# A change to a kernel

A Trainium2 kernel in raw Bass for eight cores. Each change is traced through the code before it is run; then its result is given, and at the end why.

## The inputs

The reference program's inputs, by name, type and shape, before any split over the cores:

~~~text
L0_attn_x: float32 [4, 1024, 128]
L0_attn_Wq: float32 [128, 128]
L0_attn_Wk: float32 [128, 128]
L0_attn_Wv: float32 [128, 128]
L0_attn_Wo: float32 [128, 128]
L0_attn_bo: float32 [128]
L0_attn_rel_emb: float32 [17]
L0_ffn_W_in: float32 [128, 128]
L0_ffn_b_in: float32 [128]
L0_ffn_W_gate: float32 [128, 8]
L0_ffn_b_gate: float32 [8]
L0_ffn_W1: float32 [8, 128, 512]
L0_ffn_b1: float32 [8, 512]
L0_ffn_W2: float32 [8, 512, 128]
L0_ffn_b2: float32 [8, 128]
L0_ffn_W_out: float32 [128, 128]
L0_ffn_b_out: float32 [128]
~~~

## The kernel

This version passes the check below. Parts that the changes do not touch are left out, as marked.

~~~python
from contextlib import ExitStack
from itertools import islice
import concourse.bass as bass
from concourse import mybir
F32 = mybir.dt.float32
BF16 = mybir.dt.bfloat16
I32 = mybir.dt.int32
ALU = mybir.AluOpType
ACT = mybir.ActivationFunctionType
AXX = mybir.AxisListType.X
P = 128
CORES = 8
BATCH = 4
SEQ = 1024
TILES = SEQ // P
QS = TILES // 2
CHUNK = 512
TPC = CHUNK // P
EXPERTS = 8
HID = 512
HT = HID // P
PIECES = 4
EPP = EXPERTS // PIECES
LOW_ROWS = 32
PAIR = LOW_ROWS + EXPERTS
HEADS = 16
HD = 8
CLIP = 16
GROUPS = HEADS // 4
BAND = 2 * P
EDGE = P - CLIP
LN_EPS = 1e-5
ROOT_GUESS = float(0x5F3759DF)
NEWTON_STEPS = 3
MASKED = -1e30
LOWEST = -3e38
SCALE = float(HD) ** -0.5
def columns(*widths):
    at, out = 0, {}
    for name, n in widths:
# ... lines 41 to 47 stand in the diff
P2, P2_ALL = columns(("bo", P), ("rel", CLIP + 1), ("wv", P),
                     ("wq", GROUPS * P), ("wk", GROUPS * P), ("wo", GROUPS * P))
def consts(padded):
    import numpy as np
    c = np.zeros((P, K1_ALL), np.float32)
    p = np.arange(P)
    r = p % 32
    c[:, K1["ident"]] = np.eye(P)
    c[p, K1["shift"].start + 160 + p] = 1.0
# ... lines 57 to 62 stand in the diff
    c[:, K1["kbias"]] = 1.0 * ((r >= 24) & (r <= 26))[:, None]
    c[:, K1["pad"]] = 1.0 if padded else 0.0
    c[:, K1["order"]] = EXPERTS - np.arange(EXPERTS)
    c[p, K1["head"].start + p // 32] = 1.0
    return c
def build(nc, x, k1, p1, p2, w1, w2, out):
    ctx = ExitStack()
    with ctx:
        def sb(name, shape, dt=F32):
            return ctx.enter_context(nc.sbuf_tensor(name, shape, dt))
        def sem(name):
            return ctx.enter_context(nc.semaphore(name))
        PS = ctx.enter_context(nc.psum_tensor("PS", [P, 8, CHUNK], F32))
        bank = [PS[:, i, :] for i in range(8)]
        X = sb("X", [P, TILES, P])
        c1, par1, par2 = sb("c1", [P, K1_ALL]), sb("par1", [P, P1_ALL]), sb("par2", [P, P2_ALL])
        ident, shift, neg, order = (c1[:, K1[n]] for n in ("ident", "shift", "neg", "order"))
        w_in, w_gate, b_in, b_gate, b1 = (par1[:, P1[n]] for n in ("w_in", "w_gate", "b_in", "b_gate", "b1"))
        w_out, b2t, b_out = (par1[:, P1[n]] for n in ("w_out", "b2t", "b_out"))
        bo, rel, wv = (par2[:, P2[n]] for n in ("bo", "rel", "wv"))
        wq, wk = par2[:, P2["wq"]], par2[:, P2["wk"]]
        wo = par2[:, P2["wo"]].rearrange("p (g n) -> p g n", g=GROUPS)
        W_PART = EXPERTS * HID
        weights = sb("weights", [P, 4, W_PART], BF16)
        w1_hi, w1_lo = (weights[:, k, :].rearrange("p (e h) -> p e h", e=EXPERTS) for k in (0, 1))
        w2_hi, w2_lo = (weights[:, k, :].rearrange("p (e t d) -> p e t d", e=EXPERTS, t=HT) for k in (2, 3))
        stage_km = sb("stage_km", [P, 2 * W_PART])
# ... lines 90 to 92 left out
        ident_bf, neg_bf = sb("ident_bf", [P, P], BF16), sb("neg_bf", [P, P], BF16)
        b2o, b2_hi, b2_lo = sb("b2o", [PAIR, P]), sb("b2_hi", [PAIR, P], BF16), sb("b2_lo", [PAIR, P], BF16)
        bn, mv = sb("bn", [P, TILES, 6]), sb("mv", [P, TILES, 2])
        rstd, var_eps, newton = sb("rstd", [P, TILES]), sb("var_eps", [P, TILES]), sb("newton", [P, TILES])
        xn = sb("xn", [P, TILES, P])
        t_hi, t_lo = sb("t_hi", [P, SEQ], BF16), sb("t_lo", [P, SEQ], BF16)
        xnT, h32 = sb("xnT", [P, 2, CHUNK]), sb("h32", [P, 2, CHUNK])
        shared = sb("shared", [P, (EXPERTS + HT) * CHUNK])
        shared_at = [0]
        def part_of_shared(*shape):
            n, names = 1, "abc"[:len(shape)]
            for d in shape:
                n *= d
            first = shared_at[0]
            shared_at[0] += n
            return shared[:, first:first + n].rearrange(f"p ({' '.join(names)}) -> p {' '.join(names)}",
                                                        **dict(zip(names, shape)))
        mid32 = part_of_shared(2, HT, CHUNK)
        mid_hi, mid_lo = sb("mid_hi", [P, 2, HT, CHUNK], BF16), sb("mid_lo", [P, 2, HT, CHUNK], BF16)
        routeT = sb("routeT", [PAIR, CHUNK], BF16)
        route_pair = sb("route_pair", [P, TILES, PAIR], BF16)
        logits, oh1, oh2, rtmp, route = (sb(n, [P, TILES, EXPERTS]) for n in ("logits", "oh1", "oh2", "rtmp", "route"))
        top1, top2, rt1, rt2 = (sb(n, [P, TILES]) for n in ("top1", "top2", "rt1", "rt2"))
        wq_sc = sb("wq_sc", [P, 2, GROUPS * P])
# ... lines 117 to 122 stand in the diff
        QF, QB = sb("QF", [P, GROUPS, CHUNK], BF16), sb("QB", [P, GROUPS, CHUNK], BF16)
        ip_hi = mid_lo[:, 0, 0:3, :]
        low_rows = sb("low_rows", [P, 2, P], BF16)
        PBUF = 3
        pr_hi = sb("pr_hi", [P, PBUF, CHUNK], BF16)
        Kfull = [sb("Kfull", [P, GROUPS, CHUNK], BF16), mid_hi[:, 0, :, :]]
        RING = 4
        shared_at[0] = 0
        T = part_of_shared(RING, 4, BAND)
        cs, turned = part_of_shared(2, CHUNK), part_of_shared(CHUNK)
        mxp = sb("mxp", [P, RING, 4, 3])
        M4 = sb("M4", [P, RING, P], BF16)
        nmax, nmr = sb("nmax", [P, RING, 4]), sb("nmr", [P, RING, 4])
        PT = sb("PT", [P, RING, 4, P])
        rec = sb("rec", [P, 4 * QS])
        ctxn = xnT[:, 1, :]
        s_x = [sem(f"x_loaded{c}") for c in range(2)]
        s_k1, s_p1, s_p2 = sem("constants_loaded"), sem("first_parameters_loaded"), sem("parameters_loaded")
        s_st1 = [sem(f"w1_staged{k}") for k in range(PIECES)]
        s_st2 = [sem(f"w2_staged{k}") for k in range(PIECES)]
        s_hi, s_lo = sem("w1_hi_ready"), sem("w1_lo_ready")
        s_fold, s_hi2, s_lo2 = sem("w2_folded"), sem("w2_hi_ready"), sem("w2_lo_ready")
        s_vc = sem("vector_chain")
        s_bf, s_blank = sem("bf16_constants_ready"), sem("blank_ready")
        s_b2full, s_b2sum, s_b2hi, s_b2 = (sem("b2_" + n) for n in ("folded", "summed", "hi_ready", "ready"))
        s_zero, s_one = sem("zeros_ready"), sem("ones_ready")
        s_scale, s_scaled, s_ahi, s_aw = (sem("attention_" + n) for n in ("scale", "scaled", "hi", "weights_ready"))
# ... lines 150 to 158 left out
        a = {s_: sem("attn_" + s_) for s_ in (
            "xn_ready", "tr_full", "hi_ready", "lo_ready", "x_biased", "pr_full", "pr_hi", "pr_done", "k_ready",
# ... lines 161 to 179 left out
        reader = {3: None, 4: None, 5: None, 6: None, 7: None}
        def wait_bank(pe, b):
            if reader[b] is not None:
                pe.wait_ge(*reader[b])
# ... lines 184 to 189 left out
        def dve_layer_norm(dve, t0, tiles, xn_ready, root_by_pool=False):
# ... lines 191 to 197 left out
            yield from gap(dve, dve.tensor_scalar(var_eps[:, ts], mv[:, ts, 1], LN_EPS, None, ALU.add))
            guess = dve.tensor_scalar(rstd[:].bitcast(I32)[:, ts], var_eps[:].bitcast(I32)[:, ts], -0.5, ROOT_GUESS,
                                      ALU.mult, ALU.add)
# ... lines 201 to 206 left out
            for _ in range(0 if root_by_pool else NEWTON_STEPS):
                yield from gap(dve, dve.scalar_tensor_tensor(out=newton[:, ts], in0=rstd[:, ts], scalar=-0.5, in1=rstd[:, ts],
                                                   op0=ALU.mult, op1=ALU.mult))
                yield from gap(dve, dve.tensor_tensor(newton[:, ts], newton[:, ts], var_eps[:, ts], ALU.mult))
                yield from gap(dve, dve.scalar_tensor_tensor(out=rstd[:, ts], in0=newton[:, ts], scalar=1.5, in1=rstd[:, ts],
                                                   op0=ALU.add, op1=ALU.mult))
            for t in range(t0, t0 + tiles):
                dve.tensor_scalar(xn[:, t, :], X[:, t, :], mv[:, t, 0:1], rstd[:, t:t + 1],
                                  ALU.subtract, ALU.mult).then_inc(xn_ready, 1)
                yield
        def pool_root(pool, t0, tiles):
            ts = slice(t0, t0 + tiles)
            pool.wait_ge(s_guess, 1)
            for step in range(NEWTON_STEPS):
                pool.tensor_tensor(newton[:, ts], rstd[:, ts], rstd[:, ts], ALU.mult).then_inc(s_root_chain, 1)
                pool.wait_ge(s_root_chain, 3 * step + 1)
                pool.tensor_tensor(newton[:, ts], newton[:, ts], var_eps[:, ts], ALU.mult).then_inc(s_root_chain, 1)
                pool.wait_ge(s_root_chain, 3 * step + 2)
                pool.tensor_scalar(newton[:, ts], newton[:, ts], -0.5, 1.5, ALU.mult, ALU.add).then_inc(s_root_chain, 1)
                pool.wait_ge(s_root_chain, 3 * step + 3)
                ins = pool.tensor_tensor(rstd[:, ts], rstd[:, ts], newton[:, ts], ALU.mult)
# ... lines 228 to 230 left out
        def pe_transpose_tiles(pe, b, t0, tiles, xn_ready, seen, tr_full):
            wait_bank(pe, b)
            for k in range(tiles):
                pe.wait_ge(xn_ready, seen + k + 1)
                ins = pe.matmul(bank[b][:, P * k:P * (k + 1)], xn[:, t0 + k, :], ident, start=(k == 0), stop=True,
                                is_transpose=True, skip_group_check=True)
            ins.then_inc(tr_full, 1)
        PIECE = EPP * HID
# ... lines 239 to 241 left out
        def act_w1_hi(act, k):
            act.wait_ge(s_st1[k], 16)
            act.activation(weights[:, 0, piece(k)], stage[:, 0, piece(k)], ACT.Identity).then_inc(s_hi, 1)
        def pool_w1_lo(pool, k):
            pool.wait_ge(s_hi, k + 1)
            for half in range(2):
                cols = slice(k * PIECE + half * PIECE // 2, k * PIECE + (half + 1) * PIECE // 2)
                ins = pool.tensor_tensor(weights[:, 1, cols], stage[:, 0, cols], weights[:, 0, cols], ALU.subtract)
# ... lines 250 to 252 left out
        def pe_fold(pe, e):
# ... lines 254 to 261 left out
            reader[b] = (s_lo2, e + 1)
        def act_fold(act, e):
            act.wait_ge(s_fold, e + 1)
            act.activation(w2_hi[:, e, :, :].rearrange("p t d -> p (t d)"), bank[fold_bank(e)], ACT.Identity,
                           scale=0.5).then_inc(s_hi2, 1)
        def dve_fold(dve, e):
            dve.wait_ge(s_hi2, e + 1)
            dve.scalar_tensor_tensor(out=w2_lo[:, e, :, :].rearrange("p t d -> p (t d)"), in0=bank[fold_bank(e)],
                                     scalar=0.5, in1=w2_hi[:, e, :, :].rearrange("p t d -> p (t d)"),
                                     op0=ALU.mult, op1=ALU.subtract).then_inc(s_lo2, 1)
        B2_BANK = 7
        def pe_fold_bias(pe):
            wait_bank(pe, B2_BANK)
            pe.matmul(bank[B2_BANK][0:PAIR, 0:P], b2t, w_out, start=True, stop=True).then_inc(s_b2full, 1)
            reader[B2_BANK] = (s_b2sum, 1)
        def act_fold_bias(act):
            act.wait_ge(s_b2sum, 1)
            act.activation(b2_hi[:], b2o[:], ACT.Identity, scale=0.5).then_inc(s_b2hi, 1)
        def dve_fold_bias(dve):
            dve.wait_ge(s_b2full, 1)
            dve.tensor_tensor(b2o[:], bank[B2_BANK][0:PAIR, 0:P], b_out[0:PAIR, :], ALU.add).then_inc(s_b2sum, 1)
        def dve_fold_bias_lo(dve):
            dve.wait_ge(s_b2hi, 1)
            dve.scalar_tensor_tensor(out=b2_lo[:], in0=b2o[:], scalar=0.5, in1=b2_hi[:],
                                     op0=ALU.mult, op1=ALU.subtract).then_inc(s_b2, 1)
# ... lines 287 to 314 left out
        def wait_part(engine, n, kind, q, k):
            column = {"hi": 2, "lo": 3}[kind]
# ... lines 317 to 319 left out
        def pe_ffn_transposes(pe, n, c):
# ... lines 321 to 323 left out
            reader[b] = (F[n]["xnT_ready"], c + 1)
        def pe_ffn_hidden(pe, n, c):
# ... lines 326 to 330 left out
            reader[b] = (F[n]["h32_ready"], c + 1)
        def pe_ffn_gate(pe, n, c):
# ... lines 333 to 339 left out
            reader[b] = (F[n]["lg_ready"], c + 1)
        def ffn_pe(pe, n):
            f, CH = F[n], len(CHUNKS[n])
            def route_rows(c):
# ... lines 344 to 352 left out
                reader[7] = (f["rT_ready"], c + 1)
            def bias_sum(c):
# ... lines 355 to 363 left out
                reader[6] = (f["b2_added"], c + 1)
            def up(c, e):
                cols, width = tokens_of(n, c), width_of(n, c)
# ... lines 367 to 371 left out
                for ht in range(HT):
# ... lines 373 to 376 left out
                    pe.matmul(bank[ht][:, 0:width], w_h, t_hi[:, cols], start=True, stop=False)
                    pe.matmul(bank[ht][:, 0:width], w_h, t_lo[:, cols], start=False, stop=False)
                    pe.matmul(bank[ht][:, 0:width], w_l, t_hi[:, cols], start=False, stop=True).then_inc(f["up_full"], 1)
            def down(c, e):
                s, q = e % 2, c * EXPERTS + e
                hi, lo = mid_of(mid_hi, n, q, 0, HT), mid_of(mid_lo, n, q, 0, HT)
# ... lines 383 to 385 left out
                for k, (first, last, _, _) in enumerate(PARTS[n]):
                    wait_part(pe, n, "hi", q, k)
                    wait_part(pe, n, "lo", q, k)
                    for ht in range(first, last):
                        for t in range(CHUNKS[n][c][1]):
                            o, cols = bank[4 + s][:, P * t:P * (t + 1)], slice(P * t, P * (t + 1))
                            m_h, m_l = hi[:, ht, cols], lo[:, ht, cols]
                            pe.matmul(o, m_h, w2_hi[:, e, ht, :], start=(ht == 0 and t == 0), stop=False,
                                      skip_group_check=True)
                            pe.matmul(o, m_h, w2_lo[:, e, ht, :], start=False, stop=False, skip_group_check=True)
                            ins = pe.matmul(o, m_l, w2_hi[:, e, ht, :], start=False, stop=(ht == HT - 1),
                                            skip_group_check=True)
                ins.then_inc(f["dn_full"], 1)
                reader[4 + s] = (f["added"], q + 1)
            if n == 1:
                pe.wait_ge(s_blank, 1)
                pe_blank(pe, BLANKS[0])
                pe.wait_ge(s_k1, 16)
                pe.wait_ge(s_p1, 16)
                pe_ffn_transposes(pe, n, 0)
                pe_ffn_hidden(pe, n, 0)
                pe_blank(pe, BLANKS[1])
                pe_fold(pe, 0)
                pe_ffn_gate(pe, n, 0)
                pe_fold(pe, 1)
                pe_fold_bias(pe)
            for c in range(CH):
                for e in range(EXPERTS):
                    up(c, e)
# ... lines 415 to 422 stand in the diff
                    if n == 1 and c == 0 and e < EXPERTS - 2:
                        pe_fold(pe, e + 2)
                    if (n, c, e) == (1, 1, 3):
                        attn_pe_input(pe, 0)
                    if (n, c, e) == (2, 0, 1):
                        pe_event(pe, "O", LAST_BLOCK)
                    if e == ROUTE_AT[n, c] + 1:
# ... lines 430 to 437 stand in the diff
                attn_pe_project(pe, BEHIND[0])
                for k in range(len(IN_PLACE)):
                    attn_pe_project_in_place(pe, k)
                for i in BEHIND[1:]:
                    attn_pe_project(pe, i)
        def act_ffn_transposed(act, n, c):
            act.wait_ge(F[n]["tr_full"], c + 1)
            act.activation(xnT[:, c, 0:width_of(n, c)], bank[INPUT_BANKS[n, c][0]][:, 0:width_of(n, c)],
                           ACT.Identity).then_inc(F[n]["xnT_ready"], 1)
        def act_ffn_hidden_hi(act, n, c):
            act.wait_ge(F[n]["h32_ready"], c + 1)
            act.activation(t_hi[:, tokens_of(n, c)], h32[:, c, 0:width_of(n, c)],
                           ACT.Identity).then_inc(F[n]["hi_ready"], 1)
        def act_route_exp(act, n, c):
            ts = tiles_of(n, c)
            act.wait_ge(F[n]["rt_d"], c + 1)
            act.activation(rt2[:, ts], rt1[:, ts], ACT.Exp).then_inc(F[n]["rt_e"], 1)
        def ffn_act(act, n):
            f, CH = F[n], len(CHUNKS[n])
            def route_copy(c):
                act.wait_ge(f["rT_full"], c + 1)
                act.activation(routeT[:, 0:width_of(n, c)], bank[7][0:PAIR, 0:width_of(n, c)],
                               ACT.Identity).then_inc(f["rT_ready"], 1)
            if n == 1:
                act.wait_ge(s_k1, 16)
                act.activation(ident_bf[:], ident, ACT.Identity)
                act.activation(neg_bf[:], neg, ACT.Identity).then_inc(s_bf, 1)
# ... lines 465 to 469 left out
            for c in range(CH):
                for e in range(EXPERTS):
# ... lines 472 to 487 left out
                    width = width_of(n, c)
                    for k, (first, last, hi_by, _) in enumerate(PARTS[n]):
                        if q >= UNIT_BUFFERS[n]:
                            wait_part(act, n, "lo", q - UNIT_BUFFERS[n], k)
                        for ht in range(first, last):
                            act.wait_ge(f["up_full"], q * HT + ht + 1)
                            act.activation(units_of(n, c, q, ht, ht + 1)[:, 0, :], bank[ht][:, 0:width], ACT.Relu,
                                           bias=b1[:, HT * e + ht:HT * e + ht + 1]).then_inc(f["mid32_ready"], 1)
                            if n == 1:
                                act.activation(mid_of(mid_hi, n, q, ht, ht + 1)[:, 0, :], bank[ht][:, 0:width], ACT.Relu,
                                               bias=b1[:, HT * e + ht:HT * e + ht + 1]).then_inc(f["hi_act"], 1)
                        if n == 2 and hi_by == "act":
                            act.wait_ge(f["mid32_ready"], q * HT + last)
                            act.activation(mid_of(mid_hi, n, q, first, last), units_of(n, c, q, first, last),
                                           ACT.Identity).then_inc(f["hi_act"], 1)
                        if (n, c, e, k) == (2, 0, 7, 0):
                            act_ffn_hidden_hi(act, n, 1)
                    if (n, c, e) == (1, 0, 0):
                        act_fold_bias(act)
                    if (n, c, e) == (2, 0, 5):
                        act_ffn_transposed(act, 2, 1)
                    if (n, c, e) == (1, 0, 0):
                        act_route_exp(act, 1, 0)
                    if (n, c, e) in ((1, 0, EXPERTS - 1), (2, 1, 1)):
                        act_route_exp(act, n, 1)
# ... lines 513 to 521 stand in the diff
                    attn_act_hi_in_place(act, k)
                for i in BEHIND[1:]:
                    attn_act_project(act, i)
        def dve_ffn_hidden(dve, n, c):
            dve.wait_ge(F[n]["h_full"], c + 1)
            dve.tensor_scalar(h32[:, c, 0:width_of(n, c)], bank[INPUT_BANKS[n, c][1]][:, 0:width_of(n, c)], b_in, None,
                              ALU.add).then_inc(F[n]["h32_ready"], 1)
        def dve_ffn_hidden_lo(dve, n, c):
            cols = tokens_of(n, c)
            dve.wait_ge(F[n]["hi_ready"], c + 1)
            dve.tensor_tensor(t_lo[:, cols], h32[:, c, 0:width_of(n, c)], t_hi[:, cols],
                              ALU.subtract).then_inc(F[n]["lo_ready"], 1)
        def dve_ffn_gate(dve, n, c):
            tiles = CHUNKS[n][c][1]
            dve.wait_ge(F[n]["lg_full"], c + 1)
            dve.tensor_tensor(logits[:, tiles_of(n, c), :],
                              bank[INPUT_BANKS[n, c][2]][:, 0:tiles * EXPERTS].rearrange("p (t e) -> p t e", t=tiles),
                              b_gate.unsqueeze(1).to_broadcast([P, tiles, EXPERTS]),
                              ALU.add).then_inc(F[n]["lg_ready"], 1)
            dve.wait_ge(F[n]["lg_ready"], c + 1)
        def largest(dve, bc, ordb, src, oh, top, tmp):
            yield from gap(dve, dve.tensor_reduce(top, src, AXX, ALU.max))
            yield from gap(dve, dve.tensor_tensor(oh, src, top.unsqueeze(2).to_broadcast(bc), ALU.is_ge))
            yield from gap(dve, dve.tensor_tensor(oh, oh, ordb, ALU.mult))
# ... lines 546 to 548 left out
        def route_weights(dve, n, c):
# ... lines 550 to 555 left out
            yield from gap(dve, dve.scalar_tensor_tensor(out=rm, in0=o1, scalar=LOWEST, in1=lg,
                                                         op0=ALU.mult, op1=ALU.add))
# ... lines 558 to 561 left out
            yield from gap(dve, dve.tensor_scalar(t1, r2, 1.0, None, ALU.add))
            yield from gap(dve, dve.reciprocal(t2, t1))
            yield from gap(dve, dve.tensor_tensor(r2, r2, t2, ALU.mult))
            dve.tensor_tensor(o1, o1, t2.unsqueeze(2).to_broadcast(bc), ALU.mult)
            yield from gap(dve, dve.tensor_tensor(o2, o2, r2.unsqueeze(2).to_broadcast(bc), ALU.mult))
            yield from gap(dve, dve.tensor_tensor(rte, o1, o2, ALU.add))
# ... lines 568 to 572 left out
        def ffn_dve(dve, n):
            f, CH = F[n], len(CHUNKS[n])
            def parts(c, e, between, n_between):
# ... lines 576 to 578 left out
                for k, (first, last, hi_by, lo_by) in enumerate(PARTS[n]):
                    hi, lo = mid_of(mid_hi, n, q, first, last), mid_of(mid_lo, n, q, first, last)
                    units = units_of(n, c, q, first, last)
                    if hi_by == "dve":
                        dve.wait_ge(f["mid32_ready"], q * HT + last)
                        dve.tensor_copy(hi, units).then_inc(f["hi_dve"], 1)
                        advance(between, n_between)
                    if lo_by == "dve":
                        wait_part(dve, n, "hi", q, k)
                        dve.tensor_tensor(lo, units, hi, ALU.subtract).then_inc(f["lo_dve"], 1)
                        advance(between, n_between)
            def add(c, e):
# ... lines 591 to 594 left out
                for k in range(tiles):
                    ins = dve.scalar_tensor_tensor(out=X[:, t0 + k, :], in0=bank[4 + e % 2][:, P * k:P * (k + 1)],
                                                   scalar=route[:, t0 + k, e:e + 1], in1=X[:, t0 + k, :],
                                                   op0=ALU.mult, op1=ALU.add)
                ins.then_inc(f["added"], 1)
            def add_bias(c, e):
# ... lines 601 to 604 left out
                dve.tensor_tensor(Xc, bank[6][:, 0:P * tiles].rearrange("p (t d) -> p t d", t=tiles), Xc,
                                  ALU.add).then_inc(f["b2_added"], 1)
# ... lines 607 to 617 left out
            for c in range(CH):
                for e in range(EXPERTS):
# ... lines 620 to 647 left out
                            dve.wait_ge(a["x_added"], LAST_BLOCK + 1)
                            norm = dve_layer_norm(dve, *CHUNKS[2][1], F[2]["xn_ready"], root_by_pool=True)
                            small = islice(norm, 4)
                        if (c, e) == (0, 4):
                            small = norm
                        if (c, e) == (0, 7):
                            dve_ffn_hidden_lo(dve, 2, 1)
                        if (c, e) == (1, 0):
                            dve_ffn_gate(dve, 2, 1)
                            small = route_weights(dve, 2, 1)
                        pace = 2
                        if (c, e) == (0, 0):
                            dve_event(dve, "ND", LAST_BLOCK)
                    if n == 1 and c == 0 and e < EXPERTS - 1:
                        dve_fold(dve, e + 1)
                    parts(c, e, small, pace)
                    if (n, c, e) == (1, 0, 0):
                        dve_fold_bias_lo(dve)
                    if (n, c, e) in ((1, 0, 1), (1, 0, 3), (1, 1, 0), (1, 1, 2), (1, 1, 7), (2, 0, 4), (2, 1, 2)):
                        finish(small)
                    if (n, c, e) == (2, 0, 1):
                        dve_event(dve, "OD", LAST_BLOCK)
                    if (n, c, e) == (2, 0, 6):
                        dve_ffn_hidden(dve, 2, 1)
# ... lines 672 to 686 stand in the diff
            f, CH = F[n], len(CHUNKS[n])
            if n == 1:
                for k in range(PIECES):
                    pool_w1_lo(pool, k)
                for step in range(4):
                    pool_attention_weights(pool, step)
                for part in range(2):
                    attn_pool_keys(pool, KEYS[0], 2 * part, 2 * part + 2)
        def dve_band(dve):
            dve.wait_ge(s_p2, 16)
            yield from gap(dve, dve.tensor_scalar(rel_diff[:], rel[:, 0:CLIP], rel[:, CLIP:CLIP + 1], None,
                                                  ALU.subtract))
            yield from gap(dve, dve.memset(A[:], 0.0))
            for dist in range(CLIP):
                yield from gap(dve, dve.scalar_tensor_tensor(out=A[:, EDGE:], in0=shift[:, 144 + dist:144 + dist + P + CLIP],
                                                             scalar=rel_diff[:, dist:dist + 1], in1=A[:, EDGE:],
                                                             op0=ALU.mult, op1=ALU.add))
            yield from gap(dve, dve.tensor_scalar(A[:], A[:], rel[:, CLIP:CLIP + 1], None, ALU.add))
            dve.tensor_scalar(msk[:], neg, 0.0, None, ALU.is_lt)
            yield from gap(dve, dve.tensor_scalar(m2[:], A[:, P:], -1.0, 1.0, ALU.mult, ALU.add))
            yield from gap(dve, dve.tensor_tensor(m2[:], m2[:], msk[:], ALU.mult))
            yield from gap(dve, dve.tensor_tensor(A[:, P:], A[:, P:], m2[:], ALU.add))
            dve.tensor_copy(A0[:, P:], A[:, P:])
            yield from gap(dve, dve.tensor_scalar(keep[:], c1[:, K1["pad"]], -1.0, 1.0, ALU.mult, ALU.add))
            yield from gap(dve, dve.tensor_scalar(A0[:, 0:P], A[:, 0:P], keep[:], c1[:, K1["pad"]],
                                                  ALU.mult, ALU.add))
        def attention_weight(i):
            return (wq_sc[:, 0, :], wq_sc[:, 1, :], wk)[i]
        def wa_flat(w, i):
            return w[:, i, :, :].rearrange("p g c -> p (g c)")
        def act_attention_weights(act, step):
            if step == 0:
# ... lines 719 to 724 stand in the diff
                act.activation(wq_sc[:, 0, :], wq, ACT.Identity, scale=sq_far[:]).then_inc(s_scaled, 1)
            elif step == 1:
                act.wait_ge(s_scaled, 1)
                act.activation(wa_flat(wa_hi, 0), attention_weight(0), ACT.Identity)
                act.activation(wa_flat(wa_hi, 1), attention_weight(1), ACT.Identity)
            else:
                act.activation(wa_flat(wa_hi, 2), attention_weight(2), ACT.Identity)
                act.activation(wv_hi[:], wv, ACT.Identity).then_inc(s_ahi, 1)
        def pool_attention_weights(pool, step):
            if step == 0:
                pool.wait_ge(s_ahi, 1)
            if step < 3:
                pool.tensor_tensor(wa_flat(wa_lo, step), attention_weight(step), wa_flat(wa_hi, step), ALU.subtract)
            else:
                pool.tensor_tensor(wv_lo[:], wv, wv_hi[:], ALU.subtract).then_inc(s_aw, 1)
        FAR, NEAR, KEY_EVEN, KEY_ODD = range(4)
# ... lines 741 to 753 stand in the diff
        def attn_pe_input(pe, chunk):
            b = ATTN_INPUT_BANK[chunk]
            pe_transpose_tiles(pe, b, TPC * chunk, TPC, a["xn_ready"], TPC * chunk, a["tr_full"])
            reader[b] = (a["lo_ready"], chunk + 1)
        def attn_act_input(act, chunk):
            act.wait_ge(a["tr_full"], chunk + 1)
            act.activation(t_hi[:, CHUNK * chunk:CHUNK * (chunk + 1)], bank[ATTN_INPUT_BANK[chunk]],
                           ACT.Identity).then_inc(a["hi_ready"], 1)
        def attn_dve_input(dve, chunk):
            cols = slice(CHUNK * chunk, CHUNK * (chunk + 1))
            dve.wait_ge(a["hi_ready"], chunk + 1)
            dve.tensor_tensor(t_lo[:, cols], bank[ATTN_INPUT_BANK[chunk]], t_hi[:, cols],
# ... lines 766 to 774 stand in the diff
                pe.wait_ge(s_aw, 1)
            wait_bank(pe, b)
            pe.matmul(bank[b], wa_hi[:, w, g, :], t_hi[:, cols], start=True, stop=False)
# ... lines 778 to 785 stand in the diff
            pe.matmul(bank[k], wa_hi[:, w, LOWERED, :], t_hi[:, 0:CHUNK], start=True, stop=False)
            pe.matmul(bank[k], wa_lo[:, w, LOWERED, :], t_hi[:, 0:CHUNK], start=False, stop=False)
            pe.matmul(bank[k], wa_hi[:, w, LOWERED, :], t_lo[:, 0:CHUNK], start=False,
                      stop=True).then_inc(a["ip_full"], 1)
        def attn_act_hi_in_place(act, k):
            act.wait_ge(a["ip_full"], k + 1)
            bias = c1[:, K1["kbias" if IN_PLACE[k][0] == KEY_ODD else "qbias"]]
            act.activation(ip_hi[:, k, :], bank[k], ACT.Identity, bias=bias).then_inc(a["ip_hi"], 1)
        def attn_pe_lower_in_place(pe, k):
            pe.wait_ge(a["ip_hi"], k + 1)
            rows = low_rows[:, int(IN_PLACE[k][0] == KEY_ODD), :]
            pe.matmul(bank[k], rows, ip_hi[:, k, :], start=False, stop=True,
                      skip_group_check=True).then_inc(a["ip_low"], 1)
        def attn_act_in_place(act, k):
            act.wait_ge(a["ip_low"], k + 1)
            dst = (Kfull[0], QF, QB)[k][:, LOWERED, :]
            act.activation(dst, bank[k], ACT.Identity).then_inc(a["ip_done"], 1)
        def attn_act_project(act, i):
# ... lines 804 to 810 stand in the diff
            return Kfull[int(what == KEY_EVEN)][:, g, :]
        def attn_dve_project(dve, i):
# ... lines 813 to 821 stand in the diff
            if what == KEY_EVEN:
                lo = P
                dve.scalar_tensor_tensor(out=keys_full(i)[:, 0:P], in0=hi[:, 0:P], scalar=c1[:, K1["klo0"]],
                                         in1=src[:, 0:P], op0=ALU.mult, op1=ALU.add)
            dve.scalar_tensor_tensor(out=keys_full(i)[:, lo:], in0=hi[:, lo:], scalar=c1[:, K1["klo"]],
                                     in1=src[:, lo:], op0=ALU.mult, op1=ALU.add).then_inc(a["pr_done"], 1)
        def key_place(what, g, j):
            return KM[:, g, j, :].rearrange("p (s two k) -> p s two k", two=2, k=P)[:, :, int(what == KEY_ODD), :]
        def attn_pool_keys(pool, i, first=0, last=4):
            if i == KEYS[0]:
                pool.wait_ge(s_lo, PIECES)
                pool.wait_ge(s_lo2, EXPERTS)
            pool.wait_ge(a["pr_done"], i + 1)
            for j in range(first, last):
                head = c1[:, K1["head"].start + j:K1["head"].start + j + 1]
                ins = pool.tensor_tensor(key_place(*PROJ[i], j), keys_full(i).rearrange("p (s k) -> p s k", k=P),
                                         head.unsqueeze(2).to_broadcast([P, QS, P]), ALU.mult)
            if last == 4:
                ins.then_inc(a["k_ready"], 1)
        def attn_pool_keys_in_place(pool):
            pool.wait_ge(a["ip_done"], 1)
            pool.wait_ge(a["k_first"], 1)
            for j in range(4):
                head = c1[:, K1["head"].start + j:K1["head"].start + j + 1]
                ins = pool.tensor_tensor(key_place(KEY_ODD, LOWERED, j),
                                         Kfull[0][:, LOWERED, :].rearrange("p (s k) -> p s k", k=P),
                                         head.unsqueeze(2).to_broadcast([P, QS, P]), ALU.mult)
            ins.then_inc(a["k_ready"], 1)
        def attn_act_keys(act, i, ready, first=0, last=4):
            act.wait_ge(a["pr_done"], i + 1)
            for j in range(first, last):
                head = c1[:, K1["head"].start + j:K1["head"].start + j + 1]
                ins = act.activation(key_place(*PROJ[i], j), keys_full(i).rearrange("p (s k) -> p s k", k=P), ACT.Identity,
                                     scale=head)
            if last == 4:
                ins.then_inc(ready, 1)
        def attn_dve_keys(dve, i):
            dve.wait_ge(s_lo, PIECES)
            dve.wait_ge(s_lo2, EXPERTS)
            dve.wait_ge(a["pr_done"], i + 1)
            for j in range(4):
                head = c1[:, K1["head"].start + j:K1["head"].start + j + 1]
                ins = dve.tensor_scalar(key_place(*PROJ[i], j), keys_full(i).rearrange("p (s k) -> p s k", k=P),
                                        head, None, ALU.mult)
# ... lines 866 to 868 left out
        def attn_pe_values(pe, r):
            wait_bank(pe, value_bank(r))
            for k in range(TPC):
# ... lines 872 to 875 left out
                ins = pe.matmul(o, t_lo[:, tok], wv_hi[:], start=False, stop=True, skip_group_check=True)
            ins.then_inc(a["v_full"], 1)
            reader[value_bank(r)] = (a["v_ready"], r + 1)
        def attn_act_values(act, r):
# ... lines 880 to 882 left out
            act.activation(vaug[:, TPC * r:TPC * (r + 1), :, 0:HD].rearrange("p t h d -> p (t h) d"),
                           bank[value_bank(r)].rearrange("p (th d) -> p th d", d=HD), ACT.Identity).then_inc(a["v_ready"], 1)
# ... lines 885 to 990 left out
        def pe_event(pe, kind, i):
            if kind == "B":
# ... lines 993 to 998 left out
                if t % 2 == 0 and 2 * t < len(STAGES) and n == 0 and u == 0:
                    pe.wait_ge(a["pr_done"], EVEN + g + 1)
# ... lines 1001 to 1008 left out
                for j in (2 * u, 2 * u + 1):
# ... lines 1010 to 1012 left out
                    if far:
                        ins = pe.matmul(bank[j][:, 0:far], QF[:, g, qs], KM[:, g, j, k0:k1_],
                                        start=not band, stop=True, skip_group_check=True)
                    if band:
                        ins = pe.matmul(bank[j][:, far:far + BAND], QB[:, g, qs], KM[:, g, j, k1_:k1_ + BAND],
                                        start=False, stop=True, skip_group_check=True)
                ins.then_inc(b_full[u], 1)
                for k in range(BLANKS_BEHIND.get(i, 0)):
# ... lines 1021 to 1023 left out
            elif kind == "MP":
# ... lines 1025 to 1030 left out
                pe.matmul(bank[7][:, 0:P], ident_bf[:], QF[:, g, P * s:P * (s + 1)], start=True, stop=False,
# ... lines 1032 to 1034 left out
                reader[7] = (a["mt_done"], n)
            elif kind == "S":
# ... lines 1037 to 1044 left out
                for j in range(4):
                    o = slice(P * j, P * (j + 1))
                    if kt >= 2 * s:
                        ins = pe.matmul(bk[:, o], T[:, t % RING, j, P * (kt - 2 * s):P * (kt - 2 * s + 1)], ident,
                                        start=(j == 0), stop=True, is_transpose=True, skip_group_check=True)
                    else:
                        ins = pe.matmul(bk[:, o], KM[:, g, j, P * kt:P * (kt + 1)], QF[:, g, P * s:P * (s + 1)],
                                        start=(j == 0), stop=True, skip_group_check=True)
                ins.then_inc(a["s_full"], 1)
                reader[4 + i % 2] = (a["exp_done"], i + 1)
            elif kind == "PV":
# ... lines 1056 to 1069 left out
                reader[6] = (a["cs_ready"], t // QS + 1)
            elif kind == "O":
# ... lines 1072 to 1079 left out
                reader[b] = (a["x_added"], i + 1)
# ... lines 1081 to 1086 left out
        def act_event(act, kind, i):
# ... lines 1088 to 1093 left out
            elif kind == "MA":
# ... lines 1095 to 1098 left out
                act.activation(QF[:, g, P * s:P * (s + 1)], bank[7][:, 0:P], ACT.Identity).then_inc(a["mt_done"], 1)
            elif kind == "CS":
# ... lines 1101 to 1103 left out
                act.activation(cs[:, i % 2, :], bank[6], ACT.Identity).then_inc(a["cs_ready"], 1)
# ... lines 1105 to 1112 left out
        def pool_event(pool, kind, i):
            if kind == "M":
# ... lines 1115 to 1120 left out
                if STAGES[i][1]:
# ... lines 1122 to 1126 left out
                    pool.tensor_tensor(nmr[:, r, :], m4v[:, :, 24], m4v[:, :, 25], ALU.add).then_inc(a["nm_ready"], 1)
                    pool.wait_ge(a["nm_ready"], n)
                pool.tensor_tensor(T[:, r, :, :], T[:, r, :, :],
                                   lowest[:, r, :].unsqueeze(2).to_broadcast([P, 4, BAND]),
                                   ALU.add).then_inc(a["td_ready"], 1)
                if i < 4:
                    attn_pool_keys(pool, KEYS[-1], i, i + 1)
                if i == 4:
                    pool.wait_ge(a["xn_ready"], TPC)
                    pool.tensor_tensor(X[:, 0:QS, :], X[:, 0:QS, :], bo.unsqueeze(1).to_broadcast([P, QS, P]),
                                       ALU.add).then_inc(a["x_biased"], 1)
        first_route = route_weights(nc.vector, 2, 0)
        first_norm = dve_layer_norm(nc.vector, *CHUNKS[2][0], F[2]["xn_ready"])
        def normalise(dve, i):
# ... lines 1141 to 1143 left out
            yield from gap(dve, dve.reciprocal(rec[:], blocks[:, :, HD]))
            yield from gap(dve, dve.tensor_tensor(blocks[:, :, 0:HD], blocks[:, :, 0:HD],
                                                  rec[:].unsqueeze(2).to_broadcast([P, 4 * QS, HD]), ALU.mult))
# ... lines 1147 to 1149 left out
        def dve_event(dve, kind, i):
            if kind == "R":
# ... lines 1152 to 1168 left out
                for j in (2 * u, 2 * u + 1):
                    ins = dve.tensor_tensor_reduce(out=T[:, r, j, :], in0=bank[j][:, far:far + BAND], in1=a_[:],
                                                   scale=1.0, scalar=LOWEST, op0=ALU.mult, op1=ALU.max,
                                                   accum_out=mxp[:, r, j, 2:3])
                ins.then_inc(b_free[u], 1)
            elif kind == "M":
# ... lines 1175 to 1181 left out
                if i == 0:
                    for late in range(LATE, len(PROJ)):
                        attn_dve_project(dve, late)
            elif kind == "ND":
                finish(normalise(dve, i))
            elif kind == "OD":
# ... lines 1188 to 1194 left out
                dve.tensor_tensor(Xq, bank[block_bank(i)][:, 0:P * len(slots)].rearrange("p (t d) -> p t d", d=P), Xq,
                                  ALU.add).then_inc(a["x_added"], 1)
# ... lines 1197 to 1213 left out
        def attention_pe(pe):
# ... lines 1215 to 1218 left out
            for i in range(EVEN, len(PROJ)):
                attn_pe_project(pe, i)
# ... lines 1221 to 1223 left out
        def attention_act(act):
# ... lines 1225 to 1228 left out
            attn_act_project(act, EVEN)
            attn_act_project(act, EVEN + 1)
            attn_act_values(act, 0)
            attn_act_project(act, EVEN + 2)
            attn_act_project(act, EVEN + 3)
# ... lines 1234 to 1237 left out
        def attention_dve(dve):
            dve.wait_ge(F[1]["added"], 2 * EXPERTS)
            finish(dve_layer_norm(dve, TPC, TPC, a["xn_ready"]))
            for i in BEHIND:
                if i == BEHIND[-1]:
                    attn_dve_input(dve, 1)
                attn_dve_project(dve, i)
            for i in range(EVEN, LATE):
                attn_dve_project(dve, i)
# ... lines 1247 to 1257 left out
        def _(sp):
# ... lines 1259 to 1265 left out
            sp.dma_start(c1[:], k1).then_inc(s_k1, 16)
# ... lines 1267 to 1279 left out
        def _(pool):
# ... lines 1281 to 1284 left out
            pool.memset(vaug[:, :, :, HD:HD + 1], 1.0).then_inc(s_one, 1)
# ... lines 1286 to 1303 left out
def kernel(**inputs):
# ... lines 1305 to 1311 left out
    def heads_three_times(w):
        v = np.zeros((P, HEADS, 32), np.float32)
        for r in range(3):
            v[:, :, HD * r:HD * (r + 1)] = w.reshape(P, HEADS, HD)
# ... lines 1316 to 1322 left out
    wo[:, 0:HD] = given("attn_Wo").reshape(GROUPS, 4, HD, P).transpose(1, 2, 0, 3)
# ... lines 1324 to 1332 left out
    for core in range(CORES):
# ... lines 1334 to 1343 left out
    for core in range(CORES):
# ... lines 1345 to 1347 left out
~~~

## The check

Each version is built for the chip and then run in the instruction-level simulator with its race detector on. The run must end, and the outputs must be finite and agree with the reference within bounds. A version can fail by a data race, a semaphore race, a deadlock, NaN or inf, wrong values, a read of memory that it has not written, or a refusal by the build. The simulator fills memory that was never written with NaN and refuses most reads of bytes that still belong to an earlier tile.

## Change 1, to the kernel above

~~~diff
--- before.py
+++ after.py
@@ -41,7 +41,7 @@
         out[name] = slice(at, at + n)
         at += n
     return out, at
-K1, K1_ALL = columns(("ident", P), ("shift", 320), ("neg", P), ("qlo", 1), ("klo", 1), ("klo0", 1), ("qbias", 1),
+K1, K1_ALL = columns(("ident", P), ("shift", 320), ("neg", P), ("qlo", 1), ("klo", 1), ("klo0", 1), ("qbias", 1), ("qneg", 1),
                      ("kbias", 1), ("pad", 1), ("order", EXPERTS), ("head", 4))
 P1, P1_ALL = columns(("w_in", P), ("w_gate", EXPERTS), ("b_in", 1), ("b_gate", EXPERTS), ("b1", EXPERTS * HT),
                      ("w_out", P), ("b2t", PAIR), ("b_out", P))
@@ -57,6 +57,7 @@
     c[:, K1["neg"]] = np.where(p[None, :] > p[:, None], MASKED, 0.0)
     c[:, K1["qlo"]] = (1.0 * (r == 26) - ((r >= HD) & (r < 2 * HD)))[:, None]
     c[:, K1["qbias"]] = 1.0 * (r == 26)[:, None]
+    c[:, K1["qneg"]] = -1.0 * ((r >= HD) & (r < 2 * HD))[:, None]
     klo = 1.0 * ((r == 24) | (r == 25)) - ((r >= 2 * HD) & (r < 3 * HD))
     c[:, K1["klo"]] = klo[:, None]
     c[:, K1["klo0"]] = (klo + (MASKED if padded else 0.0) * (r == 26))[:, None]
@@ -117,6 +118,7 @@
         wa_hi, wa_lo = sb("wa_hi", [P, 3, GROUPS, P], BF16), sb("wa_lo", [P, 3, GROUPS, P], BF16)
         wv_hi, wv_lo = sb("wv_hi", [P, P], BF16), sb("wv_lo", [P, P], BF16)
         A, A0 = sb("A", [P, BAND]), sb("A0", [P, BAND])
+        far_neg = sb("far_neg", [P, 1])
         sq_far, rel_diff, keep = sb("sq_far", [P, 1]), sb("rel_diff", [P, CLIP]), sb("keep", [P, 1])
         msk, m2 = sb("msk", [P, P]), sb("m2", [P, P])
         vaug = sb("vaug", [P, TILES, HEADS, 32])
@@ -415,8 +417,8 @@
                     if e == ROUTE_AT[n, c]:
                         route_rows(c)
                     if c and n == 1:
-                        if e >= 5:
-                            attn_pe_project(pe, 2 * (e - 5))
+                        if 5 <= e < 7:
+                            attn_pe_project(pe, 3 * (e - 5))
                     behind = c * EXPERTS + e - DOWN_LAG[n]
                     if behind >= 0:
                         down(*divmod(behind, EXPERTS))
@@ -430,8 +432,8 @@
                         bias_sum(c)
                     if c == 0 and 0 <= e - INPUT_AT[n] <= 2:
                         (pe_ffn_transposes, pe_ffn_hidden, pe_ffn_gate)[e - INPUT_AT[n]](pe, n, 1)
-                    if c and n == 1 and e >= 5:
-                        attn_pe_project(pe, 2 * (e - 5) + 1)
+                    if c and n == 1 and 5 <= e < 7:
+                        attn_pe_project(pe, 3 * (e - 5) + 1)
             for behind in range(CH * EXPERTS - DOWN_LAG[n], CH * EXPERTS):
                 down(*divmod(behind, EXPERTS))
             if n == 1:
@@ -513,9 +515,9 @@
                     if n == 1 and c:
                         if e == 4:
                             attn_act_input(act, 0)
-                        if e >= 5:
-                            attn_act_project(act, 2 * (e - 5))
-                            attn_act_project(act, 2 * (e - 5) + 1)
+                        if 5 <= e < 7:
+                            for i in range(3 * (e - 5), 3 * (e - 4)):
+                                attn_act_project(act, i)
             if n == 1:
                 attn_act_project(act, BEHIND[0])
                 for k in range(len(IN_PLACE)):
@@ -672,15 +674,16 @@
                     if (n, c) == (1, 1):
                         if e == 4:
                             attn_dve_input(dve, 0)
-                        if e >= 5:
-                            attn_dve_project(dve, 2 * (e - 5))
+                        if 5 <= e < 7:
+                            attn_dve_project(dve, 3 * (e - 5))
                     behind = c * EXPERTS + e - DOWN_LAG[n]
                     if behind >= 0:
                         add(*divmod(behind, EXPERTS))
                     if e == ROUTE_AT[n, c] + 1:
                         add_bias(c, e)
-                    if (n, c) == (1, 1) and e >= 5:
-                        attn_dve_project(dve, 2 * (e - 5) + 1)
+                    if (n, c) == (1, 1) and 5 <= e < 7:
+                        attn_dve_project(dve, 3 * (e - 5) + 1)
+                        attn_dve_project(dve, 3 * (e - 5) + 2)
             for behind in range(CH * EXPERTS - DOWN_LAG[n], CH * EXPERTS):
                 add(*divmod(behind, EXPERTS))
         def ffn_pool(pool, n):
@@ -719,6 +722,7 @@
                 act.wait_ge(s_p2, 16)
                 act.activation(low_rows[:, 0, :], ident, ACT.Identity, scale=c1[:, K1["qlo"]])
                 act.activation(low_rows[:, 1, :], ident, ACT.Identity, scale=c1[:, K1["klo"]])
+                act.activation(far_neg[:], rel[:, CLIP:CLIP + 1], ACT.Identity, scale=c1[:, K1["qneg"]])
                 act.activation(sq_far[:], rel[:, CLIP:CLIP + 1], ACT.Identity, scale=SCALE).then_inc(s_scale, 1)
                 act.activation(wq_sc[:, 1, :], wq, ACT.Identity, scale=SCALE)
                 act.wait_ge(s_scale, 1)
@@ -741,13 +745,13 @@
         PROJ = []
         LOWERED = GROUPS - 1
         for g in range(LOWERED):
-            PROJ += [(KEY_ODD, g), (FAR, g), (NEAR, g)]
+            PROJ += [(KEY_ODD, g), (NEAR, g), (FAR, g)]
         EVEN = len(PROJ)
         PROJ += [(KEY_EVEN, g) for g in range(GROUPS)]
         LATE = EVEN + 2
         BEHIND = range(6, EVEN)
         KEYS = [i for i, (what, _) in enumerate(PROJ) if what in (KEY_EVEN, KEY_ODD)]
-        PROJ_BANKS = (7, 6, 7, 6, 7, 6, 7, 4, 5, 7, 4, 6, 5)
+        PROJ_BANKS = (7, 6, 6, 7, 6, 6, 7, 5, 5, 7, 4, 6, 5)
         def proj_bank(i):
             return PROJ_BANKS[i]
         ATTN_INPUT_BANK = (7, 6)
@@ -766,9 +770,12 @@
                               ALU.subtract).then_inc(a["lo_ready"], 1)
         def attn_pe_project(pe, i):
             what, g = PROJ[i]
+            if what == FAR:
+                return
             chunk = 1 if what == KEY_EVEN else 0
             cols = slice(CHUNK * chunk, CHUNK * (chunk + 1))
-            w = {FAR: 0, NEAR: 1}.get(what, 2)
+            w = 1 if what == NEAR else 2
+            uses = 2 if what == NEAR else 1
             b = proj_bank(i)
             if i in (0, EVEN):
                 pe.wait_ge(a["hi_ready"], chunk + 1)
@@ -778,8 +785,8 @@
             pe.matmul(bank[b], wa_lo[:, w, g, :], t_hi[:, cols], start=False, stop=False)
             if i in (0, EVEN):
                 pe.wait_ge(a["lo_ready"], chunk + 1)
-            pe.matmul(bank[b], wa_hi[:, w, g, :], t_lo[:, cols], start=False, stop=True).then_inc(a["pr_full"], 1)
-            reader[b] = (a["pr_done"], i + 1)
+            pe.matmul(bank[b], wa_hi[:, w, g, :], t_lo[:, cols], start=False, stop=True).then_inc(a["pr_full"], uses)
+            reader[b] = (a["pr_done"], i + uses)
         IN_PLACE = ((KEY_ODD, 2), (FAR, 0), (NEAR, 1))
         def attn_pe_project_in_place(pe, k):
             w = IN_PLACE[k][1]
@@ -804,7 +811,11 @@
             act.wait_ge(a["pr_full"], i + 1)
             if i >= PBUF:
                 act.wait_ge(a["pr_done"], i + 1 - PBUF)
-            bias = c1[:, K1["qbias" if PROJ[i][0] in (FAR, NEAR) else "kbias"]]
+            if PROJ[i][0] == FAR:
+                act.activation(pr_hi[:, i % PBUF, :], bank[proj_bank(i)], ACT.Identity, scale=far_neg[:],
+                               bias=c1[:, K1["qbias"]]).then_inc(a["pr_hi"], 1)
+                return
+            bias = c1[:, K1["qbias" if PROJ[i][0] == NEAR else "kbias"]]
             act.activation(pr_hi[:, i % PBUF, :], bank[proj_bank(i)], ACT.Identity, bias=bias).then_inc(a["pr_hi"], 1)
         def keys_full(i):
             what, g = PROJ[i]
@@ -813,9 +824,12 @@
             what, g = PROJ[i]
             dve.wait_ge(a["pr_hi"], i + 1)
             src, hi = bank[proj_bank(i)], pr_hi[:, i % PBUF, :]
-            if what in (FAR, NEAR):
-                dst = QF[:, g, :] if what == FAR else QB[:, g, :]
-                dve.scalar_tensor_tensor(out=dst, in0=hi, scalar=c1[:, K1["qlo"]], in1=src,
+            if what == FAR:
+                dve.scalar_tensor_tensor(out=QF[:, g, :], in0=src, scalar=rel[:, CLIP:CLIP + 1], in1=hi,
+                                         op0=ALU.mult, op1=ALU.add).then_inc(a["pr_done"], 1)
+                return
+            if what == NEAR:
+                dve.scalar_tensor_tensor(out=QB[:, g, :], in0=hi, scalar=c1[:, K1["qlo"]], in1=src,
                                          op0=ALU.mult, op1=ALU.add).then_inc(a["pr_done"], 1)
                 return
             lo = 0
~~~

### Trace

1. The hunks, in diff order.
 - `K1` gains `qneg`, one column between `qbias` and `kbias`; `consts` fills it with -1 at r = 8..15.
 - New SBUF tensor `far_neg` [P, 1], fp32.
 - PE loop at n=1, c=1: projections at e=5 and 6 only, `3*(e-5)` and `3*(e-5)+1`.
 - ACT loop: three projections at each of e=5, 6.
 - DVE loop: one projection before `add`, two after it.
 - `act_attention_weights` step 0 writes `far_neg`.
 - `PROJ` order becomes KEY_ODD, NEAR, FAR; `PROJ_BANKS` becomes (7,6,6,7,6,6,7,5,5,7,4,6,5).
 - `attn_pe_project`: FAR returns; NEAR increments `pr_full` by 2 and sets reader `pr_done` at i+2.
 - `attn_act_project`: FAR reads the bank with `scale=far_neg[:]` and bias `qbias`.
 - `attn_dve_project`: FAR computes `QF` from `src`, the `rel` scalar and `hi`; NEAR keeps the old form for `QB`.

2. Constants. Is the new column filled? `-1.0 * ((r >= HD) & (r < 2 * HD))[:, None]` has shape [128, 1] and fits a one-column slice. All other columns are addressed by name, and `sp.dma_start(c1[:], k1)` loads the whole tensor. On the host and inside the kernel both widths come from `K1_ALL` where printed. The growth is 4 bytes in `c1` plus the tiny `far_neg`.

3. Who writes `far_neg`? ACT does, after `act.wait_ge(s_p2, 16)`; the printed n=1 path also has `act.wait_ge(s_k1, 16)`. The next `sq_far` activation increments `s_scale`, and ACT waits for it with `act.wait_ge(s_scale, 1)`. ScalarE is strict FIFO, and that wait stands before any projection. The first read is for i=2, much later. A [P, 1] fp32 scale operand is legal. This closes.

4. Arithmetic. The old `wq_sc[:, 0]` scaled input rows of `wq` by `sq_far[p]`, then summed over p. A later multiplication by `rel[p, CLIP]` on output rows agrees only if that column is the same on all partitions. `dve_band` uses the same column as scalar for query rows, and the old code used it for input rows, so the reading of one value for all partitions fits; its host fill is left out. With f that value and s the NEAR sum:
 - r 0..7 and 16..23: `hi` = 0, `QF` = bf16(s·f), the high part.
 - r 8..15: `hi` = -bf16(s·f), `QF` = s·f - bf16(s·f), the low part.
 - r 26: s = 0, `hi` = 1, `QF` = 1.
 This matches the old rows with `qlo`. The DVE instruction has one PSUM tensor input, one SBUF tensor and an SBUF pointer scalar, all from partition 0. Values close.

5. `IN_PLACE` still says `(FAR, 0), (NEAR, 1)`. Its second entries are weight indices 0 and 1, and `wq_sc[:, 0]` is still scaled and split. `attn_act_hi_in_place` uses `qbias` for both. Group 3 is unaffected.

6. Semaphore counts. `pr_full` after PE i=0, 1, 3, 4, 6, 7, 9 is 1, 3, 4, 6, 7, 9, 10. ACT waits for i+1: i=1 needs 2 and meets 3; i=2 needs 3; i=3 needs 4; i=8 needs 9; i=9 needs 10. No count is missing. Is an increment of 2 on a matmul accepted? The Trainium skill overview says compute semaphores increment by 1, as a rule of thumb; no printed builder check refuses `then_inc(..., 2)`. This stays a smaller doubt.

7. Indices used elsewhere. KEY_ODD remains at 0, 3, 6 and KEY_EVEN at 9..12, so `KEYS`, `EVEN`, `LATE` and `BEHIND` have the same values. Pool waits `pr_done` i+1 unchanged. Within a group FAR and NEAR only trade places, and both precede the next key.

8. Deadlock. At e=5 PE issues 0 after `up`, then the lagging `down`, then 1, raising `pr_full` to 3. ACT does 0, 1, 2 after its Relu parts. DVE does `parts`, 0, `add`, 1, 2. At e=6 PE i=3 on bank 7 waits `pr_done` >= 1; i=4 on bank 6 waits `reader[6]` = (`pr_done`, 3), which DVE reaches at e=5's end. ACT i=3, 4, 5 wait `pr_done` >= 1, 2, 3. At the end PE i=6 waits `pr_done` >= 4 on bank 7, and i=7 on bank 5 waits for the last `down` there: q=15, so `added` >= 16. i=12 on bank 5 waits for at least `pr_done` 9. Each wait looks back to earlier work; no cycle is found.

9. `pr_hi` ring: slots 0, 1, 2 repeat. ACT i=5 overwrites slot 2 after `pr_done` >= 3, when DVE has finished i=2. Closed.

10. Two projections now share one bank: does anything keep ACT and DVE apart there? i=1 and i=2 both use bank 6. ACT i=1 reads it and increments `pr_hi` to 2. DVE i=1 executes `dve.wait_ge(a["pr_hi"], i + 1)`, meets 2, and reads `src = bank[6]` over all 128 partitions and 512 columns. ACT i=2 executes `act.wait_ge(a["pr_full"], 3)`, already met because the NEAR matmul added 2. `if i >= PBUF` is false for i=2. ACT then reads bank 6, over the same partitions. Nothing makes ACT wait for DVE's `pr_done` of 2.

11. Middle trip: i=4 and 5, bank 6 again. ACT i=5 waits `pr_done` >= 3, which is i=2's completion, not i=4's, which would be 5. DVE i=4 may be reading bank 6. Last trip: i=7 and 8, bank 5. ACT i=8 waits `pr_done` >= 6; DVE i=7 brings 8. The same gap stands in all three groups.

12. Are two reads harmless? For bytes, yes. For PSUM, no: the Trainium skill's PSUM page states that ScalarE and VectorE on the same bank and quadrant at once raise PSUM_COLLISION, reads against reads included, and that colliding readers mostly get wrong data. In the old order every projection had its own bank: ACT i=2 read bank 7 while DVE i=1 read bank 6. Other printed pairs are ordered, as `dve_fold` behind `s_hi2` and `attn_dve_input` behind `hi_ready`. ACT i=2 is ready at the very increment that releases DVE i=1, so overlap is the normal schedule when DVE has arrived.

13. Is there a conflict with PE? `reader[b] = (a["pr_done"], i + uses)` holds the next writer until FAR is finished by DVE, which follows ACT's `pr_hi`. Writes are safe.

14. Weighing. The arithmetic, counts, ring and PE bank reuse close. What remains is the unordered ACT FAR read against the DVE NEAR read in banks 6, 6 and 5, met first at i=1/2. It fails if the detector treats two readers of a bank as the chip does. The increment of 2 is the lesser risk. The forecast is a PSUM bank conflict.

Verdict before the run: it fails with a data race (chance of passing: 32 in 100).

### Result

The version failed with a data race.

~~~text
PsumBankConflict: PSUM bank conflict (core 0): DVE READ(PS) and the earlier Activation READ(PS) both use PSUM bank 6, partitions 0-31, and nothing orders them: the earlier instruction is Activation instruction #149 and engine DVE is only synchronized with Activation instructions through #148.
Prior Instruction I-1744 : ACT Activation wait:S[attn_pr_full]>=3 out=[dt.bfloat16@pr_hi_set+1024:[[1536, 128], [1, 512]]] in=[dt.float32@PS_set+3072:[[4096, 128], [1, 512]], dt.float32@c1_set+579:[[595, 128], [1, 1]], dt.float32@far_neg_set:[[1, 128], [1, 1]], 0] func=ActivationFunctionType.Identity  update:S[attn_pr_hi]++1
Current Instruction I-749 : DVE TensorScalarPtr wait:S[attn_pr_hi]>=2 out=[dt.bfloat16@QB_set:[[2048, 128], [1, 512]]] in=[dt.bfloat16@pr_hi_set+512:[[1536, 128], [1, 512]], dt.float32@c1_set+576:[[595, 128], [1, 1]], dt.float32@PS_set+3072:[[4096, 128], [1, 512]]] op0=AluOpType.mult reverse0=False op1=AluOpType.add reverse1=False apply_transpose=False is_tensor_scalar_addr=False is_scalar_tensor_tensor=True is_tensor_tensor_scan=False negate_second_output=False  update:S[attn_pr_done]++1
~~~

## Trying a fix

Step 10 found it: I-1744 is ACT's i=2 read (`attn_pr_full` >= 3), I-749 is DVE's i=1 read (`attn_pr_hi` >= 2), both bank 6. ACT's FAR read must wait for `pr_done` >= i, which also covers pairs 4/5 and 7/8.

~~~diff
--- before.py
+++ after.py
@@ -813,4 +813,5 @@
                 act.wait_ge(a["pr_done"], i + 1 - PBUF)
             if PROJ[i][0] == FAR:
+                act.wait_ge(a["pr_done"], i)
                 act.activation(pr_hi[:, i % PBUF, :], bank[proj_bank(i)], ACT.Identity, scale=far_neg[:],
                                bias=c1[:, K1["qbias"]]).then_inc(a["pr_hi"], 1)
~~~

DVE's NEAR read raises `pr_done` to i and now precedes ACT's FAR read; DVE's FAR read already waits for ACT's `pr_hi`. No count or space changes. The new waits for 2, 5 and 8 need only DVE work whose inputs ACT has already issued, and 8 comes before `attn_dve_input(dve, 1)`. Left: a second fault hidden behind the first, in left-out waits tied to the old order or banks. Chance of passing: 86 in 100.

The patched version passed the check.

The pass confirms that with the added wait the check finds no unordered pair in the three groups and no deadlock; it was not run on a chip. This cures the fault and gives up ACT's FAR copy overlapping DVE's NEAR step. "must wait" is too strong: DVE's NEAR read could instead wait for the `pr_hi` of ACT's FAR read. Separate banks would also part the readers, but only with the sum written a second time, which the change set out to save. "only DVE work whose inputs ACT has already issued" is false: `add` also reads PE's sums.

## Why change 1 failed

The deciding rule is the Trainium skill's, on its PSUM page: ScalarE and VectorE may not access one bank and quadrant at once, reads included. The page measures an error and mostly wrong data for the readers, so an overlap on a chip does harm. Before the change, neighbours in `PROJ_BANKS` always differed, and a later matmul on the same bank waited in `wait_bank` for DVE's earlier use.

The trace in hindsight. Steps 10 and 12 decided it.

Step 12 is false in "every projection had its own bank". The old `PROJ_BANKS` gave bank 7 to five projections (0, 2, 4, 6, 9). Neighbours in the list differed, and `wait_bank` held each later matmul until `pr_done` covered the earlier use.

The patched version keeps the `uses` increment of 2, so step 6's doubt is settled for this check, as are the values of steps 4 and 5. For step 8 the pass shows no deadlock, now with the added waits. Step 4 rested on the left-out host fill of `rel`. Step 11's later pairs follow from the code, but the message does not show them.

To carry over. When a change lets two engines use one PSUM bank and quadrant, check that each access by one is ordered against each access by the other, reads included. Here the pair left open was the first engine's second read and the other engine's first. Two reads by different engines of one bank and quadrant already collide if they overlap in time.
